# A change to a kernel

A Trainium2 kernel in raw Bass. Each change is traced through the code before it is run; then its result is given, and at the end why.

## The inputs

The reference program's inputs, by name, type and shape:

~~~text
x: float32 [3125, 32]
src: int32 [53125]
dst: int32 [53125]
edge_attr_10: float32 [53125, 10]
edge_attr_16: float32 [53125, 16]
edge_attr_3: float32 [53125, 3]
edge_weight: float32 [53125]
edge_weight1: float32 [53125, 1]
L0_gnn_W1m: float32 [80, 64]
L0_gnn_b1m: float32 [64]
L0_gnn_W2m: float32 [64, 32]
L0_gnn_b2m: float32 [32]
L0_gnn_W1u: float32 [64, 64]
L0_gnn_b1u: float32 [64]
L0_gnn_W2u: float32 [64, 32]
L0_gnn_b2u: float32 [32]
L1_gnn_Wl: float32 [3, 32, 256]
L1_gnn_bl: float32 [3, 256]
L1_gnn_Wr: float32 [3, 32, 256]
L1_gnn_br: float32 [3, 256]
L1_gnn_att: float32 [3, 8, 32]
L1_gnn_conv_bias: float32 [3, 32]
L1_gnn_bn_gamma: float32 [3, 32]
L1_gnn_bn_beta: float32 [3, 32]
L2_gnn_W1: float32 [10, 16]
L2_gnn_W2: float32 [16, 896]
L3_gnn_W1: float32 [3, 32, 32]
L3_gnn_bias1: float32 [32]
L3_gnn_gamma1: float32 [32]
L3_gnn_beta1: float32 [32]
L3_gnn_W2: float32 [3, 32, 32]
L3_gnn_bias2: float32 [32]
L3_gnn_gamma2: float32 [32]
L3_gnn_beta2: float32 [32]
~~~

## The kernel

This version passes the check below. Parts that the changes do not touch are left out, as marked.

~~~python
import concourse.bass as bass
from concourse import mybir
from concourse.alu_op_type import AluOpType as ALU
from contextlib import ExitStack
import itertools
import numpy as np
F32, I32, BF16, U8, F16 = mybir.dt.float32, mybir.dt.int32, mybir.dt.bfloat16, mybir.dt.uint8, mybir.dt.float16
ACT = mybir.ActivationFunctionType
AX = mybir.AxisListType
N, D, E = 3125, 32, 53125
PN, BN = 125, 25
R, J, W = 16, 1, 128
Q, G = 4, 4
C = -(-E // (R * W))
RW = C * W
EP = R * RW
T = R * J
FW = G * W
H = 8
DS = D + H
# ... lines 21 to 24 left out
EPS = 1e-5
# ... lines 26 to 28 left out
NB = G1 * G2
def went(n, back=0):
    return n + 1 + CREDIT - back
def after(eng, sem, count):
    if count > 0:
        eng.wait_ge(sem, count)
class Mem:
    pass
class Step:
# ... lines 38 to 48 left out
    def sb(self, name, shape, dt=F32):
        return self.stack.enter_context(self.nc.sbuf_tensor(f"{self.name}_{name}", shape, dt))
    def ps(self, name, shape, dt=F32):
        return self.stack.enter_context(self.nc.psum_tensor(f"{self.name}_ps_{name}", shape, dt))
    def sems(self, *names):
        made = {n: self.nc.alloc_semaphore(f"{self.name}_{n}") for n in names}
        self.semaphores += made.values()
        return made
    def block(self):
        return self.stack.enter_context(self.nc.Block())
def allocate(nc, ctx, a):
    m = Mem()
    def sb(name, shape, dt):
        return ctx.enter_context(nc.sbuf_tensor(name, shape, dt))
    m.ident = sb("ident", [128, 128], F32)
    m.keep = sb("keep", [128, G, RW], U8)
    m.src = sb("src_ids", [128, (C + 2) * T], I32)
    m.ew = sb("edge_weight_sb", [128, C * T], F32)
    m.first = sb("first_edge", [128, BN], I32)
    m.last = sb("last_edge", [128, BN], I32)
# ... lines 69 to 73 left out
    m.h_self = sb("h_self_nodes", [128, BN, DS], F32)
    m.agg = sb("agg_nodes", [PN, BN * D], F32)
    m.rows_wide = sb("last_rows", [128, BN, DS], F32)
    m.rows = m.rows_wide[:, :, 0:D]
    m.ones = sb("ones_over_n", [PN, PN], F32)
    m.table = nc.dram_tensor("node_table", [N, D], F32).ap()
    m.starts = nc.dram_tensor("starts_dram", [SR, DS], F32).ap()
    m.wide = nc.dram_tensor("node_wide_table", [N, DS], F32).ap()
    m.sums = nc.dram_tensor("sums_dram", [EP, D], F32).ap()
    m.sums_chunks = m.sums.rearrange("(c p r) f -> c p (r f)", c=C, r=R)
# ... lines 84 to 92 left out
    return m
def link(eng, sem, count, ins):
# ... lines 95 to 108 stand in the diff
        lo = sb("dst_lo", [128, C * T], F32)
        iota_i = sb("iota_i", [128, PN], I32)
        iota = sb("iota_f", [128, PN], F32)
        node_i = sb("node_i", [128, BN], I32)
        node = sb("node_f", [128, BN], F32)
        groups_i, place_i = sb("groups_i", [PN, G1], I32), sb("place_i", [128, 1], I32)
# ... lines 115 to 131 left out
        ps_t = st.ps("cross", [R - 1, 2, 4, 128], F32)
        groups = [list(range(b, min(b + 4, BN))) for b in range(0, BN, 4)]
# ... lines 134 to 157 stand in the diff
            pool.memset(m.ident[:, :], 0.0).then_inc(s["prep"], 1)
            pool.memset(upper[:, :], 1.0).then_inc(s["prep"], 1)
            pool.iota(iota_i[:, :], [[1, PN]], base=0, channel_multiplier=0)
            pool.iota(node_i[:, :], [[1, BN]], base=0, channel_multiplier=BN)
            pool.iota(bound_i[:, :], [[RW, R - 1]], base=RW, channel_multiplier=0)
            pool.iota(groups_i[:, :], [[1, G1]], base=0, channel_multiplier=G1)
            pool.iota(place_i[:, :], [[1, 1]], base=0, channel_multiplier=1)
            pool.wait_ge(s["prep"], 2)
            pool.affine_select(out=m.ident[:, :], in_=m.ident[:, :], compare_op=ALU.not_equal, fill=1.0, base=0,
                               pattern=[[-1, 128]], channel_multiplier=1)
            pool.affine_select(out=upper[:, :], in_=upper[:, :], compare_op=ALU.is_gt, fill=0.0, base=0,
                               pattern=[[1, PN]], channel_multiplier=-1).then_inc(s["consts_made"], 1)
# ... lines 170 to 182 stand in the diff
            dve.tensor_copy(node[:, :], node_i[:, :])
            dve.tensor_copy(bound[:, :], bound_i[:, :])
            dve.tensor_copy(m.groups[:, :], groups_i[:, :])
            step(dve.tensor_copy(m.place[:, :], place_i[:, :]))
            step(dve.tensor_scalar(m.place[:, :], m.place[:, :], 1.0 / D, 0.499, ALU.mult, ALU.subtract))
# ... lines 188 to 196 left out
            def onehots(c, k):
                dve.wait_ge(s["counted"], went(c, 2))
                dve.tensor_tensor(oh_hi[:, k, :, :], iota[:, :].unsqueeze(1).broadcast_to([128, T, PN]),
                                  hi[:, bass.ds(c * T, T)].unsqueeze(2).broadcast_to([128, T, PN]), ALU.is_equal)
                dve.tensor_tensor(oh_lo[:, k, :, :], iota[:, 0:BN].unsqueeze(1).broadcast_to([128, T, BN]),
                                  lo[:, bass.ds(c * T, T)].unsqueeze(2).broadcast_to([128, T, BN]), ALU.is_equal)\
                   .then_inc(s["onehots_made"], 1)
            with dve.Fori(0, HALF) as i:
# ... lines 205 to 213 stand in the diff
            step(dve.tensor_tensor_scan(incl[:, :], tmp[:, :], cnt[:, :], 0.0, ALU.mult, ALU.add))
            dve.sem_inc(s["tot_ready"], 1)
            dve.wait_ge(s["base_ready"], 1)
            step(dve.tensor_copy(base[:, :], ps_base[:, :]))
            step(dve.tensor_scalar(lst[:, :], incl[:, :], base[:, 0:1], 1.0, ALU.add, ALU.subtract))
            step(dve.scalar_tensor_tensor(fst[:, :], lst[:, :], 1.0, cnt[:, :], ALU.add, ALU.subtract))
# ... lines 220 to 225 left out
            dve.tensor_tensor(cross[:, :, :], cross[:, :, :], cross2[:, :, :], ALU.mult).then_inc(s["crosses_made"], 1)
# ... lines 227 to 239 left out
            for t, bs in enumerate(groups):
                dve.wait_ge(s["crosses_turned"], t + 1)
                dve.tensor_copy(m.cross_t[:, bs[0]:bs[-1] + 1, :], ps_t[:, t % 2, 0:len(bs), 0:PN]).then_inc(s["crosses_copied"], 1)
        @block.tensor
        def _(pe):
            pe.sem_inc(s["counted"], CREDIT)
            pe.wait_ge(s["zero_made"], 1)
            pe.wait_ge(s["onehots_made"], went(0))
            pe.matmul(ps_cnt[:, :], zeros[:, 0:PN], zeros[:, 0:BN], start=True, stop=False)
            with pe.Fori(0, HALF) as i:
                for k in range(2):
                    pe.wait_ge(s["onehots_made"], went(i * 2 + k))
                    for t in range(T):
                        last = pe.matmul(ps_cnt[:, :], oh_hi[:, k, t, :], oh_lo[:, k, t, :], start=False, stop=False)
                    last.then_inc(s["counted"], 1)
            pe.matmul(ps_cnt[:, :], zeros[:, 0:PN], zeros[:, 0:BN], start=False, stop=True).then_inc(s["counted"], 1)
            pe.wait_ge(s["tot_ready"], 1)
            pe.wait_ge(s["consts_made"], 1)
            pe.matmul(ps_base[:, :], upper[:, :], incl[:, BN - 1:BN], start=True, stop=True).then_inc(s["base_ready"], 1)
            pe.wait_ge(s["crosses_made"], 1)
            for t, bs in enumerate(groups):
                after(pe, s["crosses_copied"], t - 1)
                for x, b in enumerate(bs):
                    last = pe.transpose(ps_t[:, t % 2, x, 0:PN], cross[:, b, :], m.ident[0:PN, 0:PN])
                last.then_inc(s["crosses_turned"], 1)
def links_step(nc, m):
# ... lines 266 to 272 stand in the diff
        ps_t = [st.ps(f"t{v}", [128, len(BLOCKS), W]) for v in range(3)]
        block = st.block()
        @block.vector
        def _(dve):
            n = [0]
            def step(ins):
                link(dve, s["chain"], n, ins)
            def order(to, v):
# ... lines 281 to 283 left out
                last.then_inc(s["ordered"], 1)
# ... lines 285 to 296 left out
            for v in range(3):
                dve.wait_ge(s["turned"], v + 1)
                full = C * T // 128
                dve.tensor_copy(turned[v][:, 0:full, :], ps_t[v][:, 0:full, :])
                dve.tensor_copy(turned[v][0:BLOCKS[-1][1], full, :], ps_t[v][0:BLOCKS[-1][1], full, :]).then_inc(s["copied"], 1)
        @block.tensor
        def _(pe):
            for v in range(3):
                pe.wait_ge(s["ordered"], v + 1)
# ... lines 306 to 311 stand in the diff
                rows = to.rearrange("c q (g w) -> (c q g) w", w=W)
# ... lines 313 to 319 stand in the diff
        tmp = st.sb("tmp", [PN, BN * D])
        mean = st.sb("mean", [PN, BN])
        var = st.sb("var", [PN, BN])
        block = st.block()
        @block.vector
        def _(dve):
            n = [0]
            def step(ins):
                link(dve, s["chain"], n, ins)
            x3 = m.x[:, :].rearrange("p (b f) -> p b f", f=D)
            t3 = tmp[:, :].rearrange("p (b f) -> p b f", f=D)
            o3 = m.h[:, :].rearrange("p (b f) -> p b f", f=D)
# ... lines 332 to 336 left out
            dve.tensor_scalar(var[:, :], var[:, :], 1.0 / D, EPS, ALU.mult, ALU.add).then_inc(s["var_ready"], 1)
            dve.wait_ge(s["std_ready"], 1)
# ... lines 339 to 342 left out
        def _(act):
            act.wait_ge(s["var_ready"], 1)
            act.activation(var[:, :], var[:, :], ACT.Sqrt).then_inc(s["std_ready"], 1)
PERIOD = 4
def publish_step(nc, m, name):
    with Step(nc, name) as st:
        s = st.sems("rows_ready", "table_stored", "rows_scattered", "border_rows", "border_stored")
        border = st.sb("border", [R, DS])
        block = st.block()
        @block.vector
        def _(dve):
            dve.tensor_copy(m.h_self[0:PN, :, 0:D], m.h[:, :].rearrange("p (b f) -> p b f", f=D)).then_inc(s["rows_ready"], 1)
        @block.sync
        def _(sp):
            sp.dma_start(m.table.rearrange("(p b) f -> p (b f)", b=BN), m.h[:, :]).then_inc(s["table_stored"], 16)
            sp.wait_ge(s["rows_ready"], 1)
            sp.dma_start(m.wide.rearrange("(p b) f -> p (b f)", b=BN), m.h_self[0:PN, :, :].rearrange("p b f -> p (b f)"))\
              .then_inc(s["table_stored"], 16)
            sp.wait_ge(s["table_stored"], 32)
            sp.wait_ge(s["rows_scattered"], 16 * BN)
            sp.wait_ge(s["border_rows"], 16)
            sp.dma_start(m.starts[0:R, :], border[:, :]).then_inc(s["border_stored"], 16)
            sp.wait_ge(s["border_stored"], 16)
# ... lines 366 to 376 left out
def collect_step(nc, m, name, sums, rows, to=None):
    with Step(nc, name) as st:
        s = st.sems("chain", "border_loaded", "border_added", "rows_gathered")
        edge = st.sb("edge", [R - 1, D])
        ps_e = st.ps("edge", [PN, 2, 16, D])
        block = st.block()
        @block.sync
        def _(sp):
            sp.dma_start(edge[:, :], sums[EP - R:EP - 1, 0:D]).then_inc(s["border_loaded"], 16)
        @block.tensor
        def _(pe):
            pe.wait_ge(s["border_loaded"], 16)
            for b in range(BN):
                last = pe.matmul(ps_e[:, b // 16, b % 16, :], m.cross_t[:, b, :], edge[:, :], start=True, stop=True)
            last.then_inc(s["border_added"], 1)
        @block.gpsimd
        def _(pool):
            for b in range(BN):
                pool.indirect_dma_start(rows[:, b, :], None, sums,
                                        bass.IndirectOffsetOnAxis(ap=m.last[:, b:b + 1], axis=0))\
                    .then_inc(s["rows_gathered"], 16)
            pool.wait_ge(s["rows_gathered"], 16 * BN)
        @block.vector
        def _(dve):
            n = [0]
            a3 = m.agg[:, :].rearrange("p (b f) -> p b f", f=D) if to is None else to
            dve.wait_ge(s["rows_gathered"], 16 * BN)
            dve.wait_ge(s["border_added"], 1)
            link(dve, s["chain"], n, dve.tensor_tensor(a3, rows[0:PN, :, 0:D], m.some[:, :].unsqueeze(2).broadcast_to([PN, BN, D]), ALU.mult))
            dve.tensor_tensor(a3[:, 0:16, :], a3[:, 0:16, :], ps_e[:, 0, :, :], ALU.add)
            link(dve, s["chain"], n, dve.tensor_tensor(a3[:, 16:BN, :], a3[:, 16:BN, :], ps_e[:, 1, 0:BN - 16, :], ALU.add))
def scan_groups(dve, m, to, new, before, c):
    for g in range(G):
        last = dve.tensor_tensor_scan(to[:, g, :], m.keep[:, g, c * W:(c + 1) * W], new[:, g, :], before[:, g, W - 1:W],
                                      ALU.mult, ALU.add)
    return last
def grant(eng, s, *names):
    for n in names:
# ... lines 415 to 432 stand in the diff
        xd = [sb(f"xd{k}", [128, G, W]) for k in range(2)]
# ... lines 434 to 436 left out
        ob = [sb(f"ob{k}", [128, R * D]) for k in range(2)]
# ... lines 438 to 442 left out
        table = sb("table", [PN, 3, NB * D], BF16)
# ... lines 444 to 449 left out
        ps_xs = ps("xs", [128, G, W])
# ... lines 451 to 454 left out
        block = st.block()
# ... lines 456 to 465 stand in the diff
            def load_links(n):
                c, q, k = PERIOD * (n // Q), n % Q, n % 2
                after(sp, s["mask_made"], (n - 1) * G1)
                sp.dma_start(grp[k][:, :], m.grp_n[c, q, :].partition_broadcast(PN)).then_inc(s[f"groups_loaded{k}"], 16)
                after(sp, s["selected"], n - 1)
# ... lines 471 to 477 stand in the diff
                sp.dma_start(w1d[32 * q:32 * q + 32, p, 64 * rr:64 * rr + 64], a.W1m[0:32, :]).then_inc(s["w_loaded"], 16)
                sp.dma_start(w1s[32 * q:32 * q + 32, p, 64 * rr:64 * rr + 64], a.W1m[32:64, :]).then_inc(s["w_loaded"], 16)
                sp.dma_start(w1e[16 * q:16 * q + 16, p, 64 * rr:64 * rr + 64], a.W1m[64:80, :]).then_inc(s["w_loaded"], 16)
                sp.dma_start(w2[64 * rr:64 * rr + 64, p, 32 * q:32 * q + 32], a.W2m).then_inc(s["w_loaded"], 16)
# ... lines 482 to 496 stand in the diff
                sp.wait_ge(s[f"sums_stored{k}"], 16 * HALF)
        @block.gpsimd
        def _(pool):
            pool.memset(w1s[:, :, :], 0.0)
# ... lines 501 to 517 stand in the diff
                    act.activation(xs[t % 2][:, :, :], ps_xs[:, :, :], ACT.Copy).then_inc(s["src_copied"], 1)
                if 0 <= t - 1 < C:
# ... lines 520 to 525 left out
                if 0 <= t - 2 < C:
                    c = t - 2
                    act.wait_ge(s["msg_made"], c + 1)
# ... lines 529 to 534 stand in the diff
        @block.tensor
        def _(pe):
            def pick(n, groups):
                for b in groups:
# ... lines 539 to 541 left out
                    for v in range(3):
                        last = pe.matmul(ps_p[n % 2][:, :], table[:, v, b * 128:(b + 1) * 128], mask[n % 2][b][:, :],
                                         start=(b == 0 and v == 0), stop=(b == G1 - 1 and v == 2))
                    if b == G1 - 1:
# ... lines 546 to 562 stand in the diff
                after(pe, s["dst_scanned"], c)
                for g in range(G):
# ... lines 565 to 587 left out
            def sums(c):
                pe.wait_ge(s["msg_scanned"], c + 1)
                after(pe, s["sums_copied"], c)
                for g in range(G):
                    last = pe.transpose(ps_s[:, g, :], sc[c % 2][:, g, :], m.ident[:, :])
                last.then_inc(s["sums_turned"], 1)
            pe.wait_ge(s["table_made"], 1)
# ... lines 595 to 601 stand in the diff
                    pick(t + LEAD, range(0, 4))
                if t < C:
                    take_in(t)
                if 0 <= t - 1 < C:
# ... lines 606 to 613 stand in the diff
            parts = [table[:, v, 0:BN * D] for v in range(3)]
            def make_masks(i):
                dve.wait_ge(s[f"groups_loaded{i % 2}"], 16 * (i // 2 + 1))
                after(dve, s["picked"], i - 1)
                for b in range(G1):
                    dve.tensor_scalar(mask[i % 2][b][:, :], grp[i % 2][:, :], m.groups[:, b:b + 1], None, ALU.is_equal)\
                       .then_inc(s["mask_made"], 1)
            def select(i):
                q, k = i % Q, i % 2
                dve.wait_ge(s[f"places_loaded{k}"], 16 * (i // 2 + 1))
                if i >= Q:
                    dve.wait_ge(s["src_turned"], PERIOD * (i // Q - 1) + 1)
                dve.wait_ge(s["picked"], i + 1)
                dve.scalar_tensor_tensor(prod[:, q, :], plc[k][:, :], m.place[:, 0:1], ps_p[k][:, :],
                                         ALU.is_equal, ALU.mult).then_inc(s["selected"], 1)
# ... lines 629 to 632 left out
            dve.tensor_tensor(parts[2], rest[:, :], parts[1], ALU.subtract).then_inc(s["table_made"], 1)
# ... lines 634 to 656 left out
def mp_update_step(nc, m):
    a = m.a
    GB = 4
    with Step(nc, "mp_update") as st:
        sb = st.sb
        ps = st.ps
        s = st.sems("w_loaded", "joined", "transposed", "copied", "hidden_made", "hidden_ready", "out_made", "added", "bias_added")
# ... lines 664 to 674 left out
        block = st.block()
        @block.sync
        def _(sp):
            sp.dma_start(w1[:, :], a.W1u).then_inc(s["w_loaded"], 16)
            sp.dma_start(w2[:, :], a.W2u).then_inc(s["w_loaded"], 16)
            sp.dma_start(b1[:, :], a.b1u.unsqueeze(1), allow_slow_non_contiguous=True).then_inc(s["w_loaded"], 16)
            sp.dma_start(b2[:, :], a.b2u.partition_broadcast(PN)).then_inc(s["w_loaded"], 16)
        @block.vector
        def _(dve):
# ... lines 684 to 687 left out
                dve.tensor_copy(bt[:, bs[0]:bs[-1] + 1, :], ps_t[:, g % 2, 0:len(bs), 0:PN]).then_inc(s["copied"], 1)
            dve.wait_ge(s["w_loaded"], 64)
            x3 = m.x[:, :].rearrange("p (b f) -> p b f", f=D)
# ... lines 691 to 696 left out
        def _(act):
            act.wait_ge(s["w_loaded"], 64)
            for g, bs in enumerate(groups):
                act.wait_ge(s["hidden_made"], g + 1)
                act.activation(hid[:, bs[0]:bs[-1] + 1, :],
                               ps_h[:, g % 2, 0:len(bs) * PN].rearrange("p (b n) -> p b n", n=PN), ACT.Relu,
                               bias=b1[:, 0:1]).then_inc(s["hidden_ready"], 1)
# ... lines 704 to 729 left out
def bn_dve(dve, s, n, b, y, out, gamma, beta):
    y3 = y[:, :].rearrange("p (b f) -> p b f", f=D)
    o3 = out[:, :].rearrange("p (b f) -> p b f", f=D)
# ... lines 733 to 736 left out
        link(dve, s["chain"], n, dve.tensor_reduce(
            b["part"][:, 1, :], b["ps"][:, 1, 0:(BN - BA) * D].rearrange("p (b f) -> p f b", f=D), AX.X, ALU.add))
        link(dve, s["chain"], n, dve.tensor_tensor(to[:, :], b["part"][:, 0, :], b["part"][:, 1, :], ALU.add))
    over_nodes(1, b["mean"])
    link(dve, s["chain"], n, dve.tensor_tensor(y3, y3, b["mean"][:, :].unsqueeze(1).broadcast_to([PN, BN, D]), ALU.subtract))
    link(dve, s["chain"], n, dve.tensor_tensor(b["sq"][:, :], y[:, :], y[:, :], ALU.mult))
# ... lines 743 to 746 left out
    link(dve, s["chain"], n, dve.tensor_tensor(b["rstd"][:, :], b["rstd"][:, :], gamma[:, :], ALU.mult))
    link(dve, s["chain"], n, dve.tensor_tensor(y3, y3, b["rstd"][:, :].unsqueeze(1).broadcast_to([PN, BN, D]), ALU.mult))
    link(dve, s["chain"], n, dve.tensor_tensor(o3, y3, beta[:, :].unsqueeze(1).broadcast_to([PN, BN, D]), ALU.add))
# ... lines 750 to 758 left out
PERIOD = 4
def gat_memory(nc, st, m):
    g = Mem()
    g.keep = st.sb("keep", [128, RW], U8)
# ... lines 763 to 770 left out
    g.mean = st.sb("mean", [128, D])
# ... lines 772 to 776 left out
    g.rows = m.rows_wide
# ... lines 778 to 782 left out
    g.sums = nc.dram_tensor("gat_sums", [EP, DS], F32).ap()
    g.sums_chunks = g.sums.rearrange("(c p r) f -> c p (r f)", c=C, r=R)
# ... lines 785 to 813 left out
def make_weights(dve, g, t, s, step):
# ... lines 815 to 822 left out
    for w, to in ((g.wl, g.lin_s), (g.wr, g.lin_d)):
# ... lines 824 to 828 left out
    for half in range(2):
        for q in range(Q):
            first = q * H + 4 * half
# ... lines 832 to 836 left out
def gat_prepare_step(nc, m, g):
    with Step(nc, "gat_prepare") as st:
# ... lines 839 to 841 left out
        run = st.sb("run", [128, RW + 2], I32)
# ... lines 843 to 846 left out
        block = st.block()
        @block.sync
        def _(sp):
            for r in range(R):
                sp.dma_start(run[H * r:H * r + H, :], m.a.dst_ext[r * RW:r * RW + RW + 2].partition_broadcast(H))\
                  .then_inc(s["ids_loaded"], 16)
            load_weights(sp, m.a, g, w, s, 0)
        @block.scalar
        def _(act):
            load_other_weights(act, m.a, g, w, s, 0)
# ... lines 857 to 859 left out
            def step(ins):
                link(dve, s["chain"], n, ins)
# ... lines 862 to 890 left out
        def _(pe):
            pe.wait_ge(s["head_ready"], 1)
            pe.transpose(ps_h[:, :], g.of_head[:, :], m.ident[:, :]).then_inc(s["head_t_made"], 1)
            pe.wait_ge(s["flags_ready"], 1)
            pe.matmul(ps_f[:, :, :], g.of_head[:, :], flags[:, :, :], start=True, stop=True).then_inc(s["flags_small"], 1)
            pe.wait_ge(s["head_t_copied"], 1)
            pe.wait_ge(s["lb_ready"], 1)
            pe.matmul(w.ps[:, :], g.of_head_t[:, :], w.bh1[:, :], start=True, stop=True).then_inc(s["lb_made"], 1)
def gat_scores_step(nc, m, g, layer):
    a = m.a
    DEEP = 3
    gathered = [c for c in range(C) if c % PERIOD]
    PICKS = Q * len(range(0, C, PERIOD))
    LEAD = Q + 1
    with Step(nc, f"gat_scores{layer}") as st:
        sb, ps = st.sb, st.ps
        s = st.sems("chain", "state_zeroed", *[f"src_rows{k}" for k in range(DEEP)],
                    *[f"starts_loaded{k}" for k in range(DEEP)], *[f"values_stored{k}" for k in range(DEEP)],
                    "src_turned", "dst_turned", "own_turned", "src_copied", "dst_scanned", "u_made", "u_bent", "logits_made",
                    "logits_taken", "args_ready", "exps_made", "summed", "table_made", "groups_loaded0", "groups_loaded1", "places_loaded0",
                    "places_loaded1", "mask_made", "mask_used", "picked", "selected", "table_stored", "features_ready", "blank_made",
                    "nodes_turned", "nodes_copied", "own_u_made", "own_u_bent", "own_logits_made", "own_biased", "own_back",
                    "own_rows", "rows_scattered", "wide_stored", "border_rows", "border_stored")
        blocks = [list(range(0, 16)), list(range(16, BN))]
        rows = [sb(f"rows{k}", [128, R, D]) for k in range(DEEP)]
# ... lines 916 to 928 left out
        border = sb("border", [R, DS])
        table = sb("table", [PN, 3, NB * D], BF16)
# ... lines 931 to 936 left out
        ps_xs = ps("xs", [128, G, W])
# ... lines 938 to 940 left out
        block = st.block()
        @block.sync
        def _(sp):
            def load(c):
                k = c % DEEP
                after(sp, s["own_turned"], c - DEEP + 1)
                sp.dma_start(starts[k][:, :, :], m.starts_chunks[c]).then_inc(s[f"starts_loaded{k}"], 16)
                sp.dma_start(begin[k][:, :, :], m.own_chunks[c]).then_inc(s[f"starts_loaded{k}"], 16)
# ... lines 949 to 1051 left out
        def _(pe):
# ... lines 1053 to 1106 left out
            def turn_nodes(v):
                to = (ps_xs, ps_xd)[v]
                for j in range(-(-len(blocks[v]) // Q)):
                    size = min(Q, len(blocks[v]) - Q * j) * D
                    first = blocks[v][Q * j] * D
# ... lines 1112 to 1167 left out
            def step(ins):
                link(dve, s["chain"], n, ins)
# ... lines 1170 to 1253 left out
def gat_softmax_step(nc, m, g, layer):
    with Step(nc, f"gat_softmax{layer}") as st:
        sb, ps = st.sb, st.ps
# ... lines 1257 to 1263 left out
        run = sb("run", [H, 2, R])
# ... lines 1265 to 1273 left out
        block = st.block()
        @block.tensor
        def _(pe):
            pe.wait_ge(s["ends_ready"], 1)
            pe.matmul(ps_e[:, :, :], g.of_head[:, :], ends[:, :, :], start=True, stop=True).then_inc(s["ends_small"], 1)
            pe.wait_ge(s["carry_ready"], 1)
            pe.matmul(ps_c[:, :, :], g.of_head_t[:, :], total[:, :, :], start=True, stop=True).then_inc(s["carry_made"], 1)
# ... lines 1281 to 1296 left out
            def step(ins):
                link(dve, s["chain"], n, ins)
# ... lines 1299 to 1347 left out
def gat_messages_step(nc, m, g, layer):
    a = m.a
    DEEP = 3
# ... lines 1351 to 1353 left out
    with Step(nc, f"gat_messages{layer}") as st:
        sb, ps = st.sb, st.ps
        s = st.sems("state_zeroed", *[f"values_loaded{k}" for k in range(DEEP)], "shifted", "alpha_made",
                    "first_made", "rest_made", "second_made", "third_made", "parts_moved0", "parts_moved1", "y_made", "y_copied",
                    "spread", "spread_copied", "own_turned", "own_copied", "weighted", "weighted_pool", "heads_added", "scanned", "sums_turned", "sums_copied",
                    "sums_stored0", "sums_stored1")
# ... lines 1360 to 1365 left out
        ob = [sb(f"ob{k}", [128, R, DS]) for k in range(2)]
# ... lines 1367 to 1370 left out
        NT = 2 * Q
        NP = 2
        NV = NT - NP
        ITEMS = NT + 2
        wide = [sb(f"wide{k}", [128, FW]) for k in range(NP)]
        block = st.block()
# ... lines 1377 to 1398 left out
            def load(c):
                k = c % DEEP
                after(sp, s["y_made"], (c - DEEP + 1) * NT)
                sp.dma_start(xs[k][:, :, :].rearrange("p g w -> p (g w)"), g.values[c]).then_inc(s[f"values_loaded{k}"], 16)
# ... lines 1403 to 1471 left out
            def sums(c):
                pe.wait_ge(s["scanned"], c + 1)
                free_slot(c + 1, NT + 1 if c + 1 < C else 0)
                to = slot(c + 1, NT + 1 if c + 1 < C else 0)
                for j in range(G):
                    last = pe.transpose(to[:, j * 128:(j + 1) * 128], sc[c % 2][:, j, :], m.ident[:, :])
                last.then_inc(s["sums_turned"], 1)
# ... lines 1479 to 1591 left out
        def _(pool):
            for c in range(C):
                for x, t in enumerate((2, 6)):
                    pool.wait_ge(s["spread_copied"], NP * c + x + 1)
                    pool.wait_ge(s["y_copied"], c * NT + t + 1)
                    after(pool, s["heads_added"], 2 * (c - 1) + x + 1)
                    pool.tensor_tensor(wx[t][:, :], wide[x][:, :], y[t][:, :], ALU.mult).then_inc(s["weighted_pool"], 1)
def gat_close_step(nc, m, g, layer):
# ... lines 1600 to 1605 left out
    with Step(nc, f"gat_close{layer}") as st:
        sb, ps = st.sb, st.ps
# ... lines 1608 to 1619 left out
        mean, rstd = sb("mean", [PN, D]), sb("rstd", [PN, D])
# ... lines 1621 to 1624 left out
        block = st.block()
# ... lines 1626 to 1639 left out
        def _(pool):
            for k, bs in enumerate(parts):
                for b in bs:
                    pool.indirect_dma_start(g.rows[:, b, :], None, g.sums,
                                            bass.IndirectOffsetOnAxis(ap=m.last[:, b:b + 1], axis=0))\
                        .then_inc(s[f"rows_gathered{k}"], 16)
# ... lines 1646 to 1710 left out
        def _(dve):
            n = [0]
            def step(ins):
                link(dve, s["chain"], n, ins)
# ... lines 1715 to 1728 left out
            def finish(k):
                held = len(parts[k])
# ... lines 1731 to 1784 left out
def equi_edges_step(nc, m):
    a = m.a
    DEEP = 3
# ... lines 1788 to 1791 left out
    with Step(nc, "equi_edges") as st:
        sb, ps = st.sb, st.ps
# ... lines 1794 to 1812 left out
        axis = sb("axis", [128, 3])
        one = sb("one", [128, 1])
        rows = [sb(f"rows{k}", [128, R, D]) for k in range(DEEP)]
# ... lines 1816 to 1825 left out
        act_t, normed = sb("acted", [128, FW]), sb("normed", [128, FW])
        ftr = sb("ftr", [128, G, W])
        sc = [sb(f"sc{k}", [128, G, W]) for k in range(2)]
        ob = [sb(f"ob{k}", [128, R * D]) for k in range(2)]
# ... lines 1830 to 1832 left out
        block = st.block()
# ... lines 1834 to 1848 left out
        def _(sp):
            def load_starts(c):
                k = c % DEEP
                after(sp, s["dst_turned"], c - DEEP + 1)
                sp.dma_start(starts[k][:, :, :], m.starts_chunks[c]).then_inc(s[f"starts_loaded{k}"], 16)
# ... lines 1854 to 1954 left out
        def _(pe):
# ... lines 1956 to 2019 left out
            for side in range(2):
                for h in range(2):
                    first, last_path = (0, 4) if h == 0 else (4, 7)
# ... lines 2023 to 2056 left out
        def _(dve):
            n = [0]
            def step(ins):
                link(dve, s["chain"], n, ins)
# ... lines 2061 to 2091 left out
                dve.tensor_tensor(normed[:, :], act_t[:, :], wts[c % DEEP][:, :], ALU.mult).then_inc(s["normed"], 1)
# ... lines 2093 to 2118 left out
            wide = red[:, G_, 8:D].rearrange("p (h i) -> p h i", i=3)
# ... lines 2120 to 2172 left out
        block = st.block()
        @block.vector
        def _(dve):
            dve.tensor_tensor(m.x[:, :], m.x[:, :], m.agg[:, :], ALU.add)
# ... lines 2177 to 2184 left out
def tag_hop_step(nc, m, table, name, x):
    AHEAD = 3
    with Step(nc, name) as st:
        sb, ps = st.sb, st.ps
        s = st.sems("table_stored", "table_made", "part_made", "state_zeroed", "src_rows0", "src_rows1", "rows_weighed",
                    "groups_loaded0", "groups_loaded1", "places_loaded0", "places_loaded1", "weights_loaded0", "weights_loaded1",
                    "mask_made", "mask_used", "picked", "selected", "reduced", "pick_weighed", "gathered", "scanned",
                    "sums_turned", "sums_copied", "sums_stored0", "sums_stored1")
        rows = [sb(f"rows{k}", [128, R, D]) for k in range(2)]
# ... lines 2194 to 2201 left out
        ob = [sb(f"ob{k}", [128, R * D]) for k in range(2)]
# ... lines 2203 to 2207 left out
        block = st.block()
# ... lines 2209 to 2240 left out
        def _(pool):
            pool.wait_ge(s["table_stored"], 16)
            for i in range(PAIRS):
                after(pool, s["rows_weighed"], i - 1)
                for r in range(R):
                    pool.indirect_dma_start(rows[i % 2][:, r, :], None, m.table,
                                            bass.IndirectOffsetOnAxis(ap=m.src[:, 2 * i * T + r:2 * i * T + r + 1], axis=0))\
                        .then_inc(s[f"src_rows{i % 2}"], 16)
# ... lines 2249 to 2314 left out
        def _(pe):
# ... lines 2316 to 2340 left out
            def sums(c):
                pe.wait_ge(s["scanned"], c + 1)
                after(pe, s["sums_copied"], c - 1)
                for g in range(G):
                    last = pe.transpose(ps_s[c % 2][:, g, :], sc[c % 2][:, g, :], m.ident[:, :])
                last.then_inc(s["sums_turned"], 1)
# ... lines 2347 to 2359 left out
        def _(act):
            for c in range(C):
                act.wait_ge(s["sums_turned"], c + 1)
                after(act, s[f"sums_stored{c % 2}"], 16 * (c // 2))
                act.activation(ob[c % 2][:, :], ps_s[c % 2][:, :, :].rearrange("p g n -> p (g n)"), ACT.Copy).then_inc(s["sums_copied"], 1)
def tag_mix_step(nc, m, name, hops, weights, bias_in, gamma_in, beta_in, last_layer):
    with Step(nc, name) as st:
        sb, ps = st.sb, st.ps
        s = st.sems("w_loaded", "transposed", "copied", "mixed", *bn_sems())
# ... lines 2369 to 2377 left out
        block = st.block()
        @block.sync
        def _(sp):
            sp.dma_start(w[:, :], weights.rearrange("k f o -> (k f) o")).then_inc(s["w_loaded"], 16)
            for to, v in ((bias, bias_in), (gamma, gamma_in), (beta, beta_in)):
                sp.dma_start(to[:, :], v.partition_broadcast(PN)).then_inc(s["w_loaded"], 16)
# ... lines 2384 to 2399 left out
        def _(act):
            bn_act(act, s, b)
# ... lines 2402 to 2404 left out
            def step(ins):
                link(dve, s["chain"], n, ins)
            for t, bs in enumerate(groups):
                dve.wait_ge(s["transposed"], t + 1)
                dve.tensor_copy(ht[:, bs[0]:bs[-1] + 1, :], ps_t[:, t % 2, 0:len(bs), 0:PN]).then_inc(s["copied"], 1)
# ... lines 2410 to 2423 left out
def tag_layer(nc, m):
    a = m.a
    norm_step(nc, m, "tag_norm")
    with Step(nc, "tag") as st:
        hops = st.sb("hops", [PN, BN, HOPS * D])
        table = st.sb("pick_table", [PN, 3, NB * D], BF16)
# ... lines 2430 to 2437 left out
        block = st.block()
        @block.vector
        def _(dve):
            dve.tensor_copy(hops[:, :, 0:D], m.h[:, :].rearrange("p (b f) -> p b f", f=D))
            dve.memset(table[:, :, BN * D:], 0.0)
def store_step(nc, m, out):
    with Step(nc, "store") as st:
        s = st.sems("out_stored")
        block = st.block()
        @block.sync
        def _(sp):
            sp.dma_start(out.rearrange("(p b) f -> p (b f)", b=BN), m.x[:, :]).then_inc(s["out_stored"], 16)
            sp.wait_ge(s["out_stored"], 16)
# ... lines 2451 to 2461 stand in the diff
        equi_layer(nc, m)
# ... lines 2463 to 2503 left out
~~~

## The check

Each version is built for the chip and then run in the instruction-level simulator with its race detector on. The run must end, and the outputs must be finite and agree with the reference within bounds. A version can fail by a data race, a semaphore race, a deadlock, NaN or inf, wrong values, a read of memory that it has not written, or a refusal by the build. The simulator fills memory that was never written with NaN and refuses most reads of bytes that still belong to an earlier tile.

## Change 1, to the kernel above

~~~diff
--- before.py
+++ after.py
@@ -95,14 +95,24 @@
     count[0] += 1
     ins.then_inc(sem, 1)
     eng.wait_ge(sem, count[0])
+PRE = 3
+PERIOD_MP = 4
+LAST_PICKED = 24
+gathered_mp = [c for c in range(C) if c % PERIOD_MP or c > LAST_PICKED]
+def gather_rows(pool, m, to, c, sem):
+    for r in range(R):
+        pool.indirect_dma_start(to[:, r, :], None, m.table, bass.IndirectOffsetOnAxis(ap=m.src[:, c * T + r:c * T + r + 1], axis=0))\
+            .then_inc(sem, 16)
 def graph_step(nc, m):
     a = m.a
     with Step(nc, "graph") as st:
         sb = st.sb
-        s = st.sems("consts_made", "dst_loaded", "small_loaded", "run_loaded0", "run_loaded1", "prep",
-                 "onehots_made", "counted", "keep_made", "tot_ready", "base_ready", "zero_made", "zero_stored",
-                 "src_loaded", "crosses_made", "crosses_turned", "crosses_copied", "chain")
-        run = [sb(f"dst_run{k}", [128, RW + 1], I32) for k in range(2)]
+        s = st.sems("consts_made", "dst_loaded", "small_loaded", *[f"run_loaded{g}" for g in range(G)], "prep",
+                 "onehots_made", "counted", "tot_ready", "base_ready", "zero_made", "zero_stored",
+                 "src_loaded", "crosses_made", "crosses_turned", "crosses_copied", "chain", "x_loaded", "var_ready", "std_ready", "h_made", "h_stored", "table_stored", "wide_stored", "pre_rows")
+        normed = sb("normed", [PN, BN * D])
+        mean, var = sb("mean", [PN, BN]), sb("var", [PN, BN])
+        run = [sb(f"dst_run{k}", [128, RW + 1], I32) for k in range(G)]
         dst = sb("dst_ids", [128, C * T], I32)
         dstf = sb("dst_f", [128, C * T], F32)
         hi = sb("dst_hi", [128, C * T], F32)
@@ -134,24 +144,24 @@
         block = st.block()
         @block.sync
         def _(sp):
+            sp.dma_start(m.x[:, :], a.x.rearrange("(p b) f -> p (b f)", b=BN)).then_inc(s["x_loaded"], 16)
             sp.dma_start(dst[:, :], a.dst_t).then_inc(s["dst_loaded"], 16)
             sp.dma_start(m.src[:, 0:C * T], a.src_t).then_inc(s["src_loaded"], 16)
             sp.dma_start(m.ew[:, :], a.ew_t).then_inc(s["small_loaded"], 16)
-            sp.dma_start(m.x[:, :], a.x.rearrange("(p b) f -> p (b f)", b=BN)).then_inc(s["small_loaded"], 16)
             sp.dma_start(m.range_dst[:, :], a.dst_ext[1:1 + EP].rearrange("(r e) -> r e", r=R)[:, 0:1],
                          allow_slow_non_contiguous=True).then_inc(s["small_loaded"], 16)
+            sp.wait_ge(s["table_stored"], 16)
             for g in range(G):
-                after(sp, s["keep_made"], g - 1)
                 for q in range(Q):
                     r = g * Q + q
-                    sp.dma_start(run[g % 2][32 * q:32 * q + 32, :], a.dst_ext[r * RW:r * RW + RW + 1].partition_broadcast(32))\
-                      .then_inc(s[f"run_loaded{g % 2}"], 16)
+                    sp.dma_start(run[g][32 * q:32 * q + 32, :], a.dst_ext[r * RW:r * RW + RW + 1].partition_broadcast(32))\
+                      .then_inc(s[f"run_loaded{g}"], 16)
             sp.wait_ge(s["zero_made"], 1)
             blank = m.starts.rearrange("(p z a) b -> p z (a b)", p=128, z=ZD)
             for z in range(ZD):
                 sp.dma_start(blank[:, z, :], zeros[:, :]).then_inc(s["zero_stored"], 16)
             sp.wait_ge(s["zero_stored"], 16 * ZD)
-            sp.wait_ge(s["small_loaded"], 48)
+            sp.wait_ge(s["small_loaded"], 32)
             sp.wait_ge(s["src_loaded"], 16)
         @block.gpsimd
         def _(pool):
@@ -170,13 +180,42 @@
             pool.memset(zeros[:, :], 0.0).then_inc(s["zero_made"], 1)
             pool.memset(m.ones[:, :], 1.0 / N)
             pool.memset(m.src[:, C * T:], 0)
+            pool.wait_ge(s["src_loaded"], 16)
+            pool.wait_ge(s["table_stored"], 16)
+            for x in range(PRE):
+                gather_rows(pool, m, m.pre[:, x, :, :], gathered_mp[x], s["pre_rows"])
+            pool.wait_ge(s["pre_rows"], 16 * R * PRE)
+        @block.scalar
+        def _(act):
+            act.wait_ge(s["var_ready"], 1)
+            act.activation(var[:, :], var[:, :], ACT.Sqrt).then_inc(s["std_ready"], 1)
+            act.wait_ge(s["h_made"], 1)
+            act.dma_start(m.table.rearrange("(p b) f -> p (b f)", b=BN), m.h[:, :]).then_inc(s["table_stored"], 16)
+            act.wait_ge(s["h_stored"], 1)
+            act.dma_start(m.wide.rearrange("(p b) f -> p (b f)", b=BN), m.h_self[0:PN, :, :].rearrange("p b f -> p (b f)"))\
+               .then_inc(s["wide_stored"], 16)
+            act.wait_ge(s["wide_stored"], 16)
         @block.vector
         def _(dve):
             n = [0]
             def step(ins):
                 link(dve, s["chain"], n, ins)
             dve.sem_inc(s["onehots_made"], CREDIT)
-            dve.memset(m.h_self[:, :, :], 0.0)
+            step(dve.memset(m.h_self[:, :, :], 0.0))
+            x3, n3, o3 = (v[:, :].rearrange("p (b f) -> p b f", f=D) for v in (m.x, normed, m.h))
+            dve.wait_ge(s["x_loaded"], 16)
+            step(dve.tensor_reduce(mean[:, :], x3, AX.X, ALU.add))
+            step(dve.tensor_scalar(mean[:, :], mean[:, :], 1.0 / D, None, ALU.mult))
+            step(dve.tensor_tensor(o3, x3, mean[:, :].unsqueeze(2).broadcast_to([PN, BN, D]), ALU.subtract))
+            step(dve.tensor_tensor(n3, o3, o3, ALU.mult))
+            step(dve.tensor_reduce(var[:, :], n3, AX.X, ALU.add))
+            dve.tensor_scalar(var[:, :], var[:, :], 1.0 / D, EPS, ALU.mult, ALU.add).then_inc(s["var_ready"], 1)
+            dve.wait_ge(s["std_ready"], 1)
+            step(dve.reciprocal(var[:, :], var[:, :]))
+            step(dve.tensor_tensor(n3, o3, var[:, :].unsqueeze(2).broadcast_to([PN, BN, D]), ALU.mult))
+            dve.tensor_scalar(m.h[:, :], normed[:, :], 0.0, None, ALU.max).then_inc(s["h_made"], 1)
+            dve.wait_ge(s["h_made"], 1)
+            dve.tensor_copy(m.h_self[0:PN, :, 0:D], o3).then_inc(s["h_stored"], 1)
             dve.wait_ge(s["dst_loaded"], 16)
             dve.wait_ge(s["consts_made"], 1)
             dve.tensor_copy(iota[:, :], iota_i[:, :])
@@ -205,9 +244,8 @@
                 for k in range(2):
                     onehots(i * 2 + k, k)
             for g in range(G):
-                dve.wait_ge(s[f"run_loaded{g % 2}"], 16 * Q * (g // 2 + 1))
-                dve.tensor_tensor(m.keep[:, g, :], run[g % 2][:, 1:RW + 1], run[g % 2][:, 0:RW],
-                                  ALU.is_equal).then_inc(s["keep_made"], 1)
+                dve.wait_ge(s[f"run_loaded{g}"], 16 * Q)
+                dve.tensor_tensor(m.keep[:, g, :], run[g][:, 1:RW + 1], run[g][:, 0:RW], ALU.is_equal)
             dve.wait_ge(s["counted"], went(C))
             step(dve.tensor_copy(cnt[:, :], ps_cnt[:, :]))
             step(dve.memset(tmp[:, :], 1.0))
@@ -266,7 +304,8 @@
     BLOCKS = [(b, min(128, C * T - b)) for b in range(0, C * T, 128)]
     with Step(nc, "links") as st:
         sb = st.sb
-        s = st.sems("chain", "ordered", "turned", "copied", "stored")
+        s = st.sems("chain", "ordered", "turned", "copied", "stored", "rows_scattered", "border_rows", "border_stored")
+        border = sb("border", [R, DS])
         src, hi, grp = sb("src", [128, C * T]), sb("hi", [128, C * T]), sb("grp", [128, C * T])
         by_q = [sb(f"by_q{v}", [128, C * T]) for v in range(3)]
         turned = [sb(f"turned{v}", [128, len(BLOCKS), W], dt) for v, dt in enumerate((F32, F16, BF16))]
@@ -306,6 +345,14 @@
                 for b, (first, size) in enumerate(BLOCKS):
                     last = pe.transpose(ps_t[v][0:size, b, :], by_q[v][:, first:first + size], m.ident[:, :])
                 last.then_inc(s["turned"], 1)
+        @block.gpsimd
+        def _(pool):
+            for b in range(BN):
+                pool.indirect_dma_start(m.starts, bass.IndirectOffsetOnAxis(ap=m.first[:, b:b + 1], axis=0),
+                                        m.h_self[:, b, :], None).then_inc(s["rows_scattered"], 16)
+                if b == BN - 3:
+                    pool.indirect_dma_start(border[:, :], None, m.wide, bass.IndirectOffsetOnAxis(ap=m.range_dst[:, 0:1], axis=0))\
+                        .then_inc(s["border_rows"], 16)
         @block.sync
         def _(sp):
             for v, to in enumerate((m.ew_n, m.grp_n, m.plc_n)):
@@ -313,7 +360,11 @@
                 sp.wait_ge(s["copied"], v + 1)
                 for b, (first, size) in enumerate(BLOCKS):
                     sp.dma_start(rows[first:first + size, :], turned[v][0:size, b, :]).then_inc(s["stored"], 16)
+            sp.wait_ge(s["rows_scattered"], 16 * BN)
+            sp.wait_ge(s["border_rows"], 16)
+            sp.dma_start(m.starts[0:R, :], border[:, :]).then_inc(s["border_stored"], 16)
             sp.wait_ge(s["stored"], 16 * 3 * len(BLOCKS))
+            sp.wait_ge(s["border_stored"], 16)
 def norm_step(nc, m, name):
     with Step(nc, name) as st:
         s = st.sems("chain", "var_ready", "std_ready")
@@ -415,18 +466,18 @@
         eng.sem_inc(s[n], CREDIT)
 def mp_edges_step(nc, m):
     a = m.a
-    DEEP = 3
-    gathered = [c for c in range(C) if c % PERIOD]
-    PICKS = Q * len(range(0, C, PERIOD))
+    DEEP, DEEP_SRC = 3, 5
+    gathered = gathered_mp
+    PICKS = Q * len(range(0, LAST_PICKED + 1, PERIOD))
     LEAD = Q
     with Step(nc, "mp_edges") as st:
         sb, ps = st.sb, st.ps
-        s = st.sems("w_zeroed", "w_loaded", "state_zeroed", *[f"src_rows{k}" for k in range(DEEP)],
+        s = st.sems("w_zeroed", "w_loaded", "state_zeroed", *[f"src_rows{k}" for k in range(DEEP_SRC)],
                     *[f"starts_loaded{k}" for k in range(DEEP)], *[f"ef_loaded{k}" for k in range(DEEP)],
                     "src_turned", "dst_turned", "src_copied", "dst_scanned", "u_made", "hidden_ready", "msg_made", "msg_ready",
                     "msg_scanned", "sums_turned", "sums_copied", "sums_stored0", "sums_stored1", "part_made", "table_made",
                     "groups_loaded0", "groups_loaded1", "places_loaded0", "places_loaded1", "mask_made", "picked", "selected")
-        rows = [sb(f"rows{k}", [128, R, D]) for k in range(DEEP)]
+        rows = [sb(f"rows{k}", [128, R, D]) for k in range(DEEP_SRC)]
         starts = [sb(f"starts{k}", [128, R, D]) for k in range(DEEP)]
         ef = [sb(f"ef{k}", [Q * 16, G, W]) for k in range(DEEP)]
         xs = [sb(f"xs{k}", [128, G, W]) for k in range(2)]
@@ -456,10 +507,12 @@
         n_w = 4 * Q + 2 + Q
         @block.sync
         def _(sp):
-            def load(c):
+            def load_starts(c):
                 k = c % DEEP
                 after(sp, s["dst_turned"], c - DEEP + 1)
                 sp.dma_start(starts[k][:, :, :], m.starts_chunks[c]).then_inc(s[f"starts_loaded{k}"], 16)
+            def load_ef(c):
+                k = c % DEEP
                 after(sp, s["u_made"], c - DEEP + 1)
                 for g in range(G):
                     sp.dma_start(ef[k][:, g, :], a.ef_t[Q * 16 * g:Q * 16 * (g + 1), c * W:(c + 1) * W]).then_inc(s[f"ef_loaded{k}"], 16)
@@ -471,7 +524,8 @@
                 sp.dma_start(plc[k][:, :], m.plc_n[c, q, :].partition_broadcast(128)).then_inc(s[f"places_loaded{k}"], 16)
             for n in range(2):
                 load_links(n)
-            load(0)
+            load_starts(0)
+            load_ef(0)
             sp.wait_ge(s["w_zeroed"], 1)
             for q in range(Q):
                 p, rr = q // 2, q % 2
@@ -482,15 +536,17 @@
                 sp.dma_start(b2[32 * q:32 * q + 32, :], a.b2m.unsqueeze(1), allow_slow_non_contiguous=True).then_inc(s["w_loaded"], 16)
             for rr in range(2):
                 sp.dma_start(b1[64 * rr:64 * rr + 64, :], a.b1m.unsqueeze(1), allow_slow_non_contiguous=True).then_inc(s["w_loaded"], 16)
-            load(1)
-            load(2)
+            for c in range(1, DEEP):
+                load_starts(c)
+                load_ef(c)
             for n in range(2, LEAD + 4):
                 load_links(n)
             for c in range(C):
                 sp.wait_ge(s["sums_copied"], c + 1)
                 sp.dma_start(m.sums_chunks[c], ob[c % 2][:, :]).then_inc(s[f"sums_stored{c % 2}"], 16)
                 if c + DEEP < C:
-                    load(c + DEEP)
+                    load_starts(c + DEEP)
+                    load_ef(c + DEEP)
                 if c + LEAD + 4 < PICKS:
                     load_links(c + LEAD + 4)
             for k in range(2):
@@ -501,17 +557,14 @@
             pool.memset(w1d[:, :, :], 0.0)
             pool.memset(w1e[:, :, :], 0.0)
             pool.memset(w2[:, :, :], 0.0).then_inc(s["w_zeroed"], 1)
-            for x, c in enumerate(gathered):
-                if x >= DEEP:
-                    pool.wait_ge(s["src_turned"], gathered[x - DEEP] + 1)
-                for r in range(R):
-                    pool.indirect_dma_start(rows[x % DEEP][:, r, :], None, m.table,
-                                            bass.IndirectOffsetOnAxis(ap=m.src[:, c * T + r:c * T + r + 1], axis=0))\
-                        .then_inc(s[f"src_rows{x % DEEP}"], 16)
+            for x, c in enumerate(gathered[PRE:]):
+                if x >= DEEP_SRC:
+                    pool.wait_ge(s["src_turned"], gathered[PRE + x - DEEP_SRC] + 1)
+                gather_rows(pool, m, rows[x % DEEP_SRC], c, s[f"src_rows{x % DEEP_SRC}"])
         @block.scalar
         def _(act):
             act.wait_ge(s["w_loaded"], 16 * n_w)
-            for t in range(C + 2):
+            for t in range(C + 3):
                 if t < C:
                     act.wait_ge(s["src_turned"], t + 1)
                     after(act, s["u_made"], t - 1)
@@ -529,6 +582,8 @@
                     after(act, s["msg_scanned"], c - 1)
                     act.activation(msg[c % 2][:, :, :].rearrange("p g w -> p (g w)"), ps_m[:, :], ACT.Identity, bias=b2[:, 0:1])\
                        .then_inc(s["msg_ready"], 1)
+                if 0 <= t - 3 < C:
+                    c = t - 3
                     act.wait_ge(s["sums_turned"], c + 1)
                     after(act, s[f"sums_stored{c % 2}"], 16 * (c // 2))
                     act.activation(ob[c % 2][:, :], ps_s[:, :, :].rearrange("p g n -> p (g n)"), ACT.Copy).then_inc(s["sums_copied"], 1)
@@ -546,17 +601,19 @@
                         last.then_inc(s["picked"], 1)
             def take_in(c):
                 k = c % DEEP
-                if c % PERIOD == 0:
+                if c not in gathered:
                     pe.wait_ge(s["selected"], Q * (c // PERIOD + 1))
                     after(pe, s["src_copied"], c)
                     for q in range(Q):
                         last = pe.matmul(ps_xs[32 * q:32 * q + 32, :, :], m.stack[:, :], prod[:, q, :], start=True, stop=True)
                 else:
-                    x = gathered.index(c)
-                    pe.wait_ge(s[f"src_rows{x % DEEP}"], 16 * T * (x // DEEP + 1))
+                    x = gathered.index(c) - PRE
+                    held = m.pre[:, PRE + x, :, :] if x < 0 else rows[x % DEEP_SRC]
+                    if x >= 0:
+                        pe.wait_ge(s[f"src_rows{x % DEEP_SRC}"], 16 * T * (x // DEEP_SRC + 1))
                     after(pe, s["src_copied"], c)
                     for g in range(G):
-                        last = pe.transpose(ps_xs[:, g, :], rows[x % DEEP][:, g * Q:(g + 1) * Q, :].rearrange("p q f -> p (q f)"),
+                        last = pe.transpose(ps_xs[:, g, :], held[:, g * Q:(g + 1) * Q, :].rearrange("p q f -> p (q f)"),
                                             m.ident[:, :])
                 last.then_inc(s["src_turned"], 1)
                 pe.wait_ge(s[f"starts_loaded{k}"], 16 * (c // DEEP + 1))
@@ -595,7 +652,7 @@
             for n in range(LEAD):
                 pick(n, range(G1))
             pe.wait_ge(s["w_loaded"], 16 * n_w)
-            for t in range(C + 2):
+            for t in range(C + 3):
                 if 0 <= t - 2 < C:
                     messages(t - 2)
                 if t + LEAD < PICKS:
@@ -606,8 +663,8 @@
                     hidden(t - 1)
                 if t + LEAD < PICKS:
                     pick(t + LEAD, range(4, G1))
-                if 0 <= t - 2 < C:
-                    sums(t - 2)
+                if 0 <= t - 3 < C:
+                    sums(t - 3)
         @block.vector
         def _(dve):
             n = [0]
@@ -2451,11 +2508,11 @@
 def program(nc, a, out):
     with ExitStack() as ctx:
         m = allocate(nc, ctx, a)
-        graph_step(nc, m)
-        links_step(nc, m)
-        norm_step(nc, m, "mp_norm")
-        publish_step(nc, m, "mp_publish")
-        mp_edges_step(nc, m)
+        with Step(nc, "early") as st:
+            m.pre = st.sb("rows", [128, PRE, R, D])
+            graph_step(nc, m)
+            links_step(nc, m)
+            mp_edges_step(nc, m)
         collect_step(nc, m, "mp_collect", m.sums, m.rows)
         mp_update_step(nc, m)
         gat_layers(nc, m)
~~~

### Trace

1. The diff, hunk by hunk.
   - Module level: adds `PRE = 3`, `LAST_PICKED = 24`, `gathered_mp` and the helper `gather_rows`.
   - `graph_step` declarations: four `run` buffers with four semaphores, `keep_made` dropped; adds `normed`, `mean`, `var` and the norm/publish semaphores.
   - Graph sync queue: `m.x` goes to `x_loaded`; `small_loaded` falls from 48 to 32; run loads wait on `table_stored`.
   - Graph Pool queue: gathers three chunks into `m.pre`. New scalar queue: Sqrt and the stores of `m.table` and `m.wide`.
   - Graph vector queue: the norm into `m.h`, the copy into `m.h_self`, and `keep` without semaphore increments.
   - `links_step`: row scatters, the border gather, and the store to `m.starts`.
   - `mp_edges_step` declarations: `DEEP_SRC = 5` for `rows`; `DEEP` stays 3 for `starts` and `ef`.
   - Edge sync queue: `load` is split into `load_starts` and `load_ef`.
   - Edge Pool queue: gathers skip the first three chunks.
   - Edge scalar queue and PE: loops run to `C + 3`, with sums and their copy moved from `t - 2` to `t - 3`; `take_in` reads `m.pre` or `rows`.
   - `program`: norm and publish calls removed, an "early" step holds `m.pre`.

2. Sizes. C = ceil(53125 / 2048) = 26, RW = 3328, T = 16. `m.pre` takes 3·16·32·4 = 6144 bytes per partition. Two more `run` buffers take 2·3329·4 = 26,632 bytes, and `normed` takes 3200. Many graph buffers are left out, so the total cannot be formed.

3. The norm chain in the graph. Does each read follow its write? `m.x` is read after `wait_ge(s["x_loaded"], 16)`. The six reductions and products go through `step`, apart from the `var` scaling, which raises `var_ready`. ACT waits for that, and DVE then waits on `std_ready`. `m.h` raises `h_made`, waited on by ACT before the table store and by DVE before the `h_self` copy. The `h_self` memset is itself a `step`. `act.wait_ge(s["h_stored"], 1)` guards the wide store.

4. Could the graph hang on `table_stored`? Its raiser needs `h_made`. DVE reaches that after only `x_loaded` and `std_ready`, and `x_loaded` belongs to the first DMA on the sync queue. Sync issues `dst` and `src` before waiting, and Pool makes its constants and `zeros` before waiting. No cycle appears. `small_loaded` now has two DMAs, 32 in all, matching the final wait. Uses of it in left-out lines are not visible.

5. The early gathers. Pool waits on `src_loaded` 16 and `table_stored` 16. The Trainium skill says a DMA's data has landed only once the full 16 has arrived, so both index and table are complete. `pre_rows` reaches 3·16·16 = 768, which is what `16 * R * PRE` asks for.

6. Run buffers. Each `run[g]` is written by four DMAs raising `run_loaded{g}` to 64, and `dve.wait_ge(s[f"run_loaded{g}"], 16 * Q)` asks for 64. With no buffer reused, the removed `keep_made` wait has nothing left to guard.

7. Links step. The scatters read `m.h_self` and write `m.starts`; the zeroing of `m.starts` ended with `sp.wait_ge(s["zero_stored"], 16 * ZD)` in the earlier block. The border store waits for all 25 scatters and the gather, so its overlap with scattered rows is ordered.

8. `take_in` indices. `gathered_mp` omits 0, 4, ..., 24, which is seven chunks, and PICKS = 4·7 = 28 as before. Chunk 1 gives x = -3 and `m.pre[:, 0]`; chunk 3 gives x = -1 and index 2. Chunk 5 gives x = 0 and waits for `src_rows0` ≥ 256, which its 16 gathers raise. Pool reuses a slot after `gathered[PRE + x - 5] + 1`, the chunk that last occupied it. The indices agree.

9. Does moving sums to `t - 3` leave the sync queue's loads early enough? Chunks preloaded into `starts` are 0, then `for c in range(1, DEEP)`, thus 1 and 2. In the main loop, sync runs `sp.wait_ge(s["sums_copied"], c + 1)` first and only then `load_starts(c + DEEP)`. Chunk 3 is therefore issued only after `sums_copied` ≥ 1.

10. PE by hand.
    - t = 0: `take_in(0)`, `starts_loaded0` ≥ 16, met by the preload.
    - t = 1: `take_in(1)`, `starts_loaded1` ≥ 16, met.
    - t = 2: `messages(0)`, `take_in(2)` with `starts_loaded2` ≥ 16, met, then `hidden(1)`. No sums now, since t - 3 = -1.
    - t = 3: `messages(1)`, picks, then `take_in(3)`. Chunk 3 is read from `m.pre`, `src_turned` is raised, and then `pe.wait_ge(s[f"starts_loaded{k}"], 16 * (c // DEEP + 1))` with k = 0 asks for 32.
    `starts_loaded0` stands at 16, from chunk 0 alone.

11. Who can raise it to 32? Only `load_starts(3)`, which sync issues after `sums_copied` ≥ 1. That increment is on ACT's copy in its `t - 3` branch, for c = 0 after `act.wait_ge(s["sums_turned"], 1)`. The increment of `sums_turned` is on the last transpose of PE's `sums(0)`, called as `sums(t - 3)` at t = 3, after `take_in(3)` in program order. PE waits at `take_in(3)`, so `sums(0)` is never issued.

12. Could the order be rescued? The PE's wait holds its own instruction stream; the Trainium skill describes only LDWEIGHTS being pulled ahead of in-flight matmuls, with MATMULs in program order, and these transposes sit behind a blocked wait. Deeper source rows do not help, because `starts` still uses `DEEP` = 3. Before the change `sums(0)` ran at the end of t = 2, ahead of `take_in(3)`, so the load came in time. The cycle is PE → sync → ACT → PE.

13. Remaining places, briefly. `ef` chunk 3 has the same source, behind the same wait. Links are preloaded to n = 7, and iteration 3 picks n = 7, so the picks are not what stops first. `sc` has two slots, and `sums(c)` at t = c + 3 precedes `messages(c + 2)` at t = c + 4, so the later scan order is sound on the printed lines. The DVE loop is left out and does not enter the cycle.

14. Forecast. The graph and links moves should hold on their printed waits. The shifted sums should create a certain cycle in `mp_edges` at t = 3: PE waits for `starts_loaded0` = 32, sync for `sums_copied` = 1, ACT for `sums_turned` = 1. No schedule avoids it, so the version should hang before producing an output.

Verdict before the run: it deadlocks (chance of passing: 3 in 100).

### Result

The version deadlocked.

~~~text
DeadlockException: Deadlock detected!
simulate(): machine quiescent with 5 timeline(s) still parked — deadlock:
  Core 0: ACT waits for PE, PE waits for SP, SP waits for ACT.
  The program has branches, so an instruction said to be still to come may never run.
  Core 0: ACT is stuck at I-1897 (EventSemaphore, just before kernel.py:577): mp_edges_u_made (Sem118) is 2 and must be >= 3. PE I-2520 (Matmult, kernel.py:636) would add 1, but comes 16 instructions after I-2502, where PE is stuck; 23 more instructions would add to it.
  Core 0: PE is stuck at I-2502 (EventSemaphore, just before kernel.py:622): mp_edges_starts_loaded0 (Sem108) is 16 and must be >= 32. SP I-798 (DMACopy, kernel.py:513) would add 16, but comes 1 instruction after I-796, where SP is stuck; 7 more instructions would add to it.
  Core 0: SP is stuck at I-796 (DMACopy, kernel.py:546): mp_edges_sums_copied (Sem124) is 0 and must be >= 1. ACT I-1903 (Activation, kernel.py:589) would add 1, but comes 4 instructions after I-1897, where ACT is stuck; 25 more instructions would add to it.
  Core 0: DVE is stuck at I-4082 (EventSemaphore, just before kernel.py:461): mp_edges_dst_turned (Sem115) is 3 and must be >= 4. PE I-2506 (Matmult, kernel.py:622) would add 1, but comes 4 instructions after I-2502, where PE is stuck; 22 more instructions would add to it.
  ... the rest is left out
~~~

## Trying a fix

Steps 9 to 11 found it: PE holds at `mp_edges_starts_loaded0` 16 of 32, SP at `mp_edges_sums_copied` 0 of 1, ACT at `mp_edges_u_made` 2 of 3, before its sums copy. The repair tried here issues iteration c's loads before that iteration's sums wait, restoring their old phase.

~~~diff
--- before.py
+++ after.py
@@ -543,6 +543,4 @@
                 load_links(n)
             for c in range(C):
-                sp.wait_ge(s["sums_copied"], c + 1)
-                sp.dma_start(m.sums_chunks[c], ob[c % 2][:, :]).then_inc(s[f"sums_stored{c % 2}"], 16)
                 if c + DEEP < C:
                     load_starts(c + DEEP)
@@ -550,4 +548,6 @@
                 if c + LEAD + 4 < PICKS:
                     load_links(c + LEAD + 4)
+                sp.wait_ge(s["sums_copied"], c + 1)
+                sp.dma_start(m.sums_chunks[c], ob[c % 2][:, :]).then_inc(s[f"sums_stored{c % 2}"], 16)
             for k in range(2):
                 sp.wait_ge(s[f"sums_stored{k}"], 16 * HALF)
~~~

Chunk 3 now waits only for `dst_turned` 1 and `u_made` 1. Chunk c + 3 follows the copy of sums c - 1, made at t = c + 2, before PE needs it. `load_links` keeps its own guards and its old phase. Counts and space do not change. The left-out DVE guards on `sc`, and faults that the hang hid in later steps, remain the risk, but passing is likely. Chance of passing: 83 in 100.

The patched version passed the check.

The run confirms that issuing iteration c's loads before its sums wait ends the deadlock, and that no hidden fault follows in the simulator; the patched version was not run on a chip. The patch cures the fault and keeps `sums(t - 3)`. It gives up issuing store c ahead of chunk c + 3's loads. Those loads still follow the wait for `sums_copied` ≥ c. The forecast left the unprinted DVE guards open. Its "waits only for `dst_turned` 1 and `u_made` 1" names only the guards of chunk 3's own loads. In the sync queue they also stand behind `load_links(7)`, which waits for `mask_made` 6 * `G1` and `selected` 6. The latter needs `pick(5)`, which PE issues at t = 1, so it adds no cycle.

## Why change 1 failed

The rule comes from the code's wait order: a load must not stand behind a result that PE produces only after it consumes that load. In the passing kernel `sums(t - 2)` ended trip 2, so sums 0 came before `take_in(3)`. A chip would hang too (not run): the hang page of the Trainium skill names unsatisfiable semaphore waits as a cause.

The trace in hindsight. The forecast was right, and for the right cause. Steps 9 to 11 decided it.

Step 14 is false in "ACT for `sums_turned` = 1": ACT was parked earlier in the same trip, at `u_made` 2 needing 3. That wait is not in the printed lines, and the cycle has the same three engines.

Recounted and right: C = 26, seven picked chunks, PICKS = 28, 768 for `pre_rows`, 256 for `src_rows0`, and n = 7 as the last preloaded link. The first result settles that the run got through the graph and links steps into `mp_edges`; the patched version passed the whole check. Step 2 left the space total open; the program was built. Step 13 set the unprinted DVE loop aside, and the patched version passed with that loop unchanged.

To carry over. When a software-pipelined stage is delayed by a trip on one engine, recheck each queue that issues prefetches only after that stage's result: here, whether the load for trip 3 is issued without a result that PE produces only after consuming it.
